# A change to a kernel

A Trainium2 kernel in Tile for eight cores. Each change is traced through the code before it is run; then its result is given, and at the end why.

## The inputs

From the reference program:

~~~python
kernel_name = 'mk_seq_postln_d1_jaxref_r4_5cb9ad'
_drawn_inputs = setup_float32
def setup_float32(seed: int=0):
    np.random.seed(seed)
    _w = jnp.asarray
    def _L0_attn_setup():
        import jax, jax.numpy as jnp
        import numpy as np
        B, S, E, H = (2, 512, 256, 16)
        D = E // H
        key = jax.random.key(0)
        ks = jax.random.split(key, 8)
        hidden_states = jax.random.normal(ks[0], (B, S, E), dtype=jnp.float32)
        Wq = jax.random.normal(ks[1], (E, E), dtype=jnp.float32) * 0.02
        Wk = jax.random.normal(ks[2], (E, E), dtype=jnp.float32) * 0.02
        Wv = jax.random.normal(ks[3], (E, E), dtype=jnp.float32) * 0.02
        bq = jnp.zeros((E,), jnp.float32)
        bk = jnp.zeros((E,), jnp.float32)
        bv = jnp.zeros((E,), jnp.float32)
        eye = jnp.eye(E, dtype=jnp.float32)
        Wfq = eye + jax.random.normal(ks[4], (E, E), dtype=jnp.float32) * 0.02
        Wfk = eye + jax.random.normal(ks[5], (E, E), dtype=jnp.float32) * 0.02
        bfq = jnp.zeros((E,), jnp.float32)
        bfk = jnp.zeros((E,), jnp.float32)
        return dict(hidden_states=hidden_states, Wq=Wq, bq=bq, Wk=Wk, bk=bk, Wv=Wv, bv=bv, Wfq=Wfq, bfq=bfq, Wfk=Wfk, bfk=bfk)
    _L0_attn_in = _L0_attn_setup()
    def _L0_ffn_setup():
        import jax, jax.numpy as jnp
        import numpy as np
        B, S, D, T = (4, 1024, 256, 8)
        key = jax.random.key(0)
        k1, k2, k3, k4 = jax.random.split(key, 4)
        x = jax.random.normal(k1, (B, S, D), dtype=jnp.float32)
        tile_sigs = jax.random.normal(k2, (T, D), dtype=jnp.float32)
        bound = 1.0 / np.sqrt(D)
        W = jax.random.uniform(k3, (T, D, D), minval=-bound, maxval=bound, dtype=jnp.float32)
        b = jax.random.uniform(k4, (T, D), minval=-bound, maxval=bound, dtype=jnp.float32)
        return {'x': x, 'tile_sigs': tile_sigs, 'W': W, 'b': b}
    _L0_ffn_in = _L0_ffn_setup()
    _d = {'L0_attn_hidden_states': _L0_attn_in['hidden_states'], 'L0_attn_Wq': _L0_attn_in['Wq'], 'L0_attn_bq': _L0_attn_in['bq'], 'L0_attn_Wk': _L0_attn_in['Wk'], 'L0_attn_bk': _L0_attn_in['bk'], 'L0_attn_Wv': _L0_attn_in['Wv'], 'L0_attn_bv': _L0_attn_in['bv'], 'L0_attn_Wfq': _L0_attn_in['Wfq'], 'L0_attn_bfq': _L0_attn_in['bfq'], 'L0_attn_Wfk': _L0_attn_in['Wfk'], 'L0_attn_bfk': _L0_attn_in['bfk'], 'L0_ffn_tile_sigs': _L0_ffn_in['tile_sigs'], 'L0_ffn_W': _L0_ffn_in['W'], 'L0_ffn_b': _L0_ffn_in['b']}
    _x0 = _d['L0_attn_hidden_states']
    _d['L0_attn_hidden_states'] = jax.random.normal(jax.random.fold_in(jax.random.key(0), 1), (4, 1024, 256), dtype=_x0.dtype)
    del _x0
    return _d
def setup_float32(seed=0):
    import zlib
    import numpy as np
    out = dict(_drawn_inputs(seed))
    spreads = {'L0_attn_bq': (0.0, 0.8),
     'L0_attn_bk': (0.0, 0.723),
     'L0_attn_bv': (0.0, 0.1),
     'L0_attn_bfq': (0.0, 0.414),
     'L0_attn_bfk': (0.0, 0.8)}
    factors = {'L0_attn_Wq': 3.13, 'L0_attn_Wfq': 3.15}
    for name, (base, spread) in spreads.items():
        noise = np.random.default_rng([zlib.crc32(name.encode()), seed]).standard_normal(out[name].shape)
        drawn = base * np.exp(spread * noise) if base else spread * noise
        out[name] = jnp.asarray(drawn.astype(out[name].dtype))
    for name, factor in factors.items():
        out[name] = (out[name] * factor).astype(out[name].dtype)
    return out
def setup_inputs():
    return {k: jnp.asarray(v).astype(jnp.bfloat16) for k, v in setup_float32(0).items()}
~~~

## The kernel

This version passes the check below.

~~~python
from contextlib import ExitStack
import concourse.bass as bass
from concourse import mybir
from concourse.libnrt import PhysicalAddress, logical_to_physical_core_id
from concourse.replica_groups import get_dma_mask_from_physical
ACT = mybir.ActivationFunctionType
ALU = mybir.AluOpType
AX = mybir.AxisListType
ET = mybir.EngineType
F32 = mybir.dt.float32
BF = mybir.dt.bfloat16
U32 = mybir.dt.uint32
EPS = 1e-5
PSUM = bass.MemoryType.PSUM
GROUPS = [list(range(8))]
def input_shard_spec():
    return {"L0_attn_hidden_states": (("core_a", "core_b"), "hbm", None)}
def kernel(tc, ins, outs):
    nc = tc.nc
    x_d = ins["L0_attn_hidden_states"]
    out_d = outs[0]
    pe, dve, act, pool = nc.tensor, nc.vector, nc.scalar, nc.gpsimd
    with (
        tc.tile_pool(name="const", bufs=1) as cp,
        tc.tile_pool(name="small", bufs=4) as sp,
        tc.tile_pool(name="xmp", bufs=4) as xp,
        tc.tile_pool(name="ps", bufs=4, space=PSUM) as ps,
        ExitStack() as es,
    ):
        def bank(tag, shape, dt=F32):
            return ps.tile(shape, dt, name=tag)
        wfk = cp.tile([128, 2, 256], BF, name="wfk")
        wk = cp.tile([128, 2, 256], BF, name="wk")
        x = cp.tile([128, 4, 256], BF, name="x")
        wv = cp.tile([128, 2, 256], BF, name="wv")
        wfq = cp.tile([128, 2, 256], BF, name="wfq")
        wq = cp.tile([128, 2, 256], BF, name="wq")
        wx = cp.tile([128, 8, 2, 256], BF, name="wx")
        bcol = cp.tile([128, 2, 2], BF, name="bcol")
        browk = cp.tile([1, 256], BF, name="browk")
        browq = cp.tile([128, 256], BF, name="browq")
        sig = cp.tile([128, 256], BF, name="sig")
        bx = cp.tile([128, 256], BF, name="bx")
        every = cp.tile([128, 8, 4, 256], BF, name="every")
        kvx = cp.tile([128, 2, 136], BF, name="kvx")
        ident = cp.tile([128, 128], BF, name="ident")
        ones = cp.tile([128, 256], BF, name="ones")
        biask = cp.tile([128, 256], BF, name="biask")
        biasq = cp.tile([128, 256], BF, name="biasq")
        biasv = cp.tile([128, 256], BF, name="biasv")
        sel = cp.tile([128, 256], BF, name="sel")
        dve.memset(ones[:], 1.0)
        dve.memset(sig[:], 0.0)
        dve.memset(browq[:], 0.0)
        dve.memset(biasv[:], 0.0)
        dve.memset(biask[:], 0.0)
        dve.memset(bx[:], 0.0)
        dve.memset(biasq[:], 0.0)
        dve.memset(sel[:], 0.0)
        dve.memset(sel[:, 64:65], 1.0)
        dve.memset(sel[:, 96:97], 1.0)
        rm = lambda n: ins[n][:, :].rearrange("(o p) m -> p o m", p=128)
        cm = lambda n: ins[n][:, :].rearrange("(p c) e -> p c e", c=2)
        xv = x_d[:, :, :].flatten().rearrange("(p j f) -> p j f", p=128, j=4)
        with tc.manual_schedule(engines={ET.Pool, ET.SP}):
            pool.memset(ident[:], 0.0)
            pool.affine_select(out=ident[:], in_=ident[:], compare_op=ALU.not_equal, fill=1.0, base=0, pattern=[[-1, 128]], channel_multiplier=1)
            pool.dma_start(out=browk[:], in_=ins["L0_attn_bfk"][:].unsqueeze(0))
            pool.dma_start(out=browq[0:1, :], in_=ins["L0_attn_bfq"][:].unsqueeze(0))
            pool.dma_start(out=bcol[:, :, 1], in_=ins["L0_attn_bq"][:].rearrange("(p c) -> p c", c=2))
            nc.scalar.preload_act_table_set("natural_log_exp_and_others")
            nc.sync.dma_start(out=wfk[:], in_=rm("L0_attn_Wfk"))
            nc.scalar.dma_start(out=x[:, 0:2], in_=xv[:, 0:2])
            nc.sync.dma_start(out=wk[:], in_=cm("L0_attn_Wk"))
            nc.scalar.dma_start(out=bcol[:, :, 0], in_=ins["L0_attn_bk"][:].rearrange("(p c) -> p c", c=2))
            nc.sync.dma_start(out=wv[:], in_=rm("L0_attn_Wv"))
            nc.scalar.dma_start(out=x[:, 2:4], in_=xv[:, 2:4])
            nc.sync.dma_start(out=wfq[:], in_=rm("L0_attn_Wfq"))
            nc.sync.dma_start(out=wq[:], in_=cm("L0_attn_Wq"))
            pool.dma_start(out=biasv[0:1, :], in_=ins["L0_attn_bv"][:].unsqueeze(0))
            pool.dma_start(out=sig[0:8, :], in_=ins["L0_ffn_tile_sigs"][:, :])
            pool.dma_start(out=bx[0:8, :], in_=ins["L0_ffn_b"][:, :])
            pool.dma_start(out=bx[32:40, :], in_=ins["L0_ffn_b"][:, :])
            for h in range(4):
                nc.sync.dma_start(
                    out=wx[:, 2 * h : 2 * h + 2], in_=ins["L0_ffn_W"][2 * h : 2 * h + 2, :, :].rearrange("t (c p) e -> p t c e", p=128)
                )
        cc = es.enter_context(tc.collective(replica_groups=GROUPS, shared_outs=[kvx[:], every[:]], sems=6))
        bm = cp.tile([128, 136], BF, name="bm")
        pool.memset(bm[:], 1.0)
        bmv = bm[:, 0:128].rearrange("p (h d) -> p h d", d=16)
        bm8 = bm[:, 128:136]
        pool.affine_select(out=bm8, in_=bm8, compare_op=ALU.is_ge, fill=0.0, base=0, pattern=[[-16, 8]], channel_multiplier=1)
        pool.affine_select(out=bm8, in_=bm8, compare_op=ALU.is_ge, fill=0.0, base=15, pattern=[[16, 8]], channel_multiplier=-1)
        pool.affine_select(out=bmv, in_=bmv, compare_op=ALU.is_ge, fill=0.0, base=0, pattern=[[-16, 8], [0, 16]], channel_multiplier=1)
        pool.affine_select(out=bmv, in_=bmv, compare_op=ALU.is_ge, fill=0.0, base=15, pattern=[[16, 8], [0, 16]], channel_multiplier=-1)
        iota8 = cp.tile([128, 8], F32, name="iota8")
        pool.iota(iota8[:], pattern=[[1, 8]], base=0, channel_multiplier=0, allow_small_or_imprecise_dtypes=True)
        ohp = cp.tile([128, 2, 128], BF, name="ohp")
        pool.memset(ohp[:], 0.0)
        inv256 = cp.tile([128, 1], BF, name="inv256")
        cen0 = cp.tile([128, 128], BF, name="cen0")
        cen1 = cp.tile([128, 128], BF, name="cen1")
        xT = cp.tile([128, 2, 512], BF, name="xT")
        wfkT = cp.tile([128, 2, 256], BF, name="wfkT")
        wfqT = cp.tile([128, 2, 256], BF, name="wfqT")
        rhsk = cp.tile([128, 2, 512], BF, name="rhsk")
        rhsq = cp.tile([128, 2, 256], BF, name="rhsq")
        ek = cp.tile([128, 4, 256], BF, name="ek")
        va = cp.tile([128, 4, 2, 136], BF, name="va")
        kvo = cp.tile([128, 2, 136], BF, name="kvo")
        eq = cp.tile([128, 4, 256], BF, name="eq")
        qT = cp.tile([128, 2, 512], BF, name="qT")
        sgn = cp.tile([128, 256], BF, name="sgn")
        sgnT = cp.tile([128, 2, 8], BF, name="sgnT")
        sgnc = cp.tile([128, 2, 9], BF, name="sgnc")
        attn = cp.tile([128, 4, 256], BF, name="attn")
        hT = cp.tile([128, 4, 2, 128], BF, name="hT")
        attnT = cp.tile([128, 2, 512], BF, name="attnT")
        bx1 = cp.tile([128, 256], BF, name="bx1")
        it = cp.tile([128, 8, 128], BF, name="it")
        bxs = cp.tile([128, 2, 256], BF, name="bxs")
        sq = cp.tile([128, 4, 2, 128], BF, name="sq")
        idxB = cp.tile([128, 512], BF, name="idxB")
        mk = cp.tile([128, 8, 512], BF, name="mk")
        oh = cp.tile([128, 2, 128], BF, name="oh")
        z = cp.tile([128, 4, 256], BF, name="z")
        cen = [cen0, cen1]
        def js(j):
            return slice(j * 128, (j + 1) * 128)
        def wT(tags, src, strided):
            split = len(tags) == 2
            p = [bank(t, [128, 256], BF) for t in tags] if split else bank(tags, [128, 2, 256], BF)
            for c in range(2):
                for o in range(2):
                    blk = src[:, o, bass.DynSlice(c, 128, 2)] if strided else src[:, o, js(c)]
                    pe.transpose(p[c][:, js(o)] if split else p[:, c, js(o)], blk, ident[:])
            return p
        def product(tags, w, wfT):
            split = len(tags) == 2
            p = [bank(t, [128, 256]) for t in tags] if split else bank(tags, [128, 2, 256])
            for i in range(2):
                for c in range(2):
                    pe.matmul(p[i][:] if split else p[:, i, :], w[:, c, js(i)], wfT[:, c, :], start=c == 0, stop=c == 1)
            return p
        def x_T(tag, h):
            p = bank(tag, [128, 2, 256], BF)
            for j in range(2):
                for c in range(2):
                    pe.transpose(p[:, c, js(j)], x[:, 2 * h + j, js(c)], ident[:])
            return p
        pk, nmk, zk, rz, pv_ = [None] * 4, [None] * 4, [None] * 4, [None] * 4, [None] * 4
        def k_mm(tag, j):
            pk[j] = bank(tag, [128, 256])
            for c in range(2):
                pe.matmul(pk[j][:], xT[:, c, js(j)], rhsk[:, c, 0:256], start=c == 0, stop=False)
            pe.matmul(pk[j][:], ones[:, 0:128], biask[:], start=False, stop=True)
        def v_mm(tag, *tiles):
            p = bank(tag, [128, len(tiles), 256])
            for i, j in enumerate(tiles):
                pv_[j] = p[:, i]
                for c in range(2):
                    pe.matmul(pv_[j], xT[:, c, js(j)], rhsk[:, c, 256:512], start=c == 0, stop=False)
                pe.matmul(pv_[j], ones[:, 0:128], biasv[:], start=False, stop=True)
        def k_max(j):
            nmk[j] = sp.tile([128, 1], F32, name="nmk")
            dve.tensor_reduce(nmk[j][:], pk[j][:], AX.X, ALU.max, negate=True)
        def k_exp(j):
            zk[j] = sp.tile([128, 1], F32, name="zk")
            act.activation(ek[:, j, :], pk[j][:], ACT.Exp, bias=nmk[j][:], accum_out=zk[j][:])
        def k_rz(j):
            rz[j] = sp.tile([128, 1], F32, name="rz")
            dve.reciprocal(rz[j][:], zk[j][:])
            pool.tensor_copy(va[:, j, :, 128:136], rz[j][:].unsqueeze(2).to_broadcast([128, 2, 8]))
        def v_scale(j):
            src = pv_[j].rearrange("p (g d) -> p g d", g=2)
            if j < 3:
                dve.tensor_scalar(va[:, j, :, 0:128], src, rz[j][:], None, ALU.mult)
            else:
                act.activation(va[:, j, :, 0:128], src, ACT.Copy, scale=rz[j][:])
        def kv_mm(kv, j):
            for g in range(2):
                pe.matmul(kv[:, g, :], ek[:, j, js(g)], va[:, j, g, :], start=j == 0 and g == 0, stop=j == 3 and g == 1)
        pq, nmq = [None] * 4, [None] * 4
        def q_mm(tag, j):
            pq[j] = bank(tag, [128, 256])
            for c in range(2):
                pe.matmul(pq[j][:], xT[:, c, js(j)], rhsq[:, c, :], start=c == 0, stop=False)
            pe.matmul(pq[j][:], ones[:, 0:128], biasq[:], start=False, stop=True)
        def q_max(j):
            nmq[j] = sp.tile([128, 1], F32, name="nmq")
            dve.tensor_reduce(nmq[j][:], pq[j][:], AX.X, ALU.max, negate=True)
        def q_exp(j):
            act.activation(eq[:, j, :], pq[j][:], ACT.Exp, bias=nmq[j][:])
        def q_T(j, eng):
            p = bank("b", [128, 2, 128], BF)
            for g in range(2):
                pe.transpose(p[:, g, :], eq[:, j, js(g)], ident[:])
            if eng == "v":
                dve.tensor_copy(qT[:, :, js(j)], p[:])
            else:
                act.copy(qT[:, :, js(j)], p[:])
        cx, hb = [None] * 4, [None] * 4
        def ctx(j, src):
            if src is kvo:
                cx[j] = bank("c", [128, 512])
            for g in range(2):
                pe.matmul(cx[j][:, 136 * g : 136 * g + 136], qT[:, g, js(j)], src[:, g, :], start=src is kvo and g == 0, stop=src is kvx and g == 1)
        def h_x(j):
            hb[j] = bank("b", [128, 2, 128])
            for c in range(2):
                pe.matmul(hb[j][:, c, :], x[:, j, js(c)], ident[:], start=c == 0, stop=False)
        def h_attn(j):
            for c in range(2):
                pe.matmul(hb[j][:, c, :], attn[:, j, js(c)], ident[:], start=False, stop=c == 1)
        def h_out(j):
            act.copy(hT[:, j], hb[j][:])
        def scores_x(j):
            for c in range(2):
                pe.matmul(cx[j][:, 272:281], xT[:, c, js(j)], sgnc[:, c, :], start=c == 0, stop=False)
        def scores_attn(j):
            for c in range(2):
                pe.matmul(cx[j][:, 272:281], attnT[:, c, js(j)], sgnc[:, c, :], start=False, stop=c == 1)
        def colsum(p, src, lo, hi):
            pe.matmul(p[:], ident[:], src[:], start=True, stop=False)
            for t in range(lo, hi):
                for c in range(2):
                    pe.matmul(p[:], sel[:, 56 - t : 184 - t], wx[:, t, c, :], start=False, stop=t == hi - 1 and c == 1)
        aT = [None] * 4
        def attn_T(j):
            aT[j] = bank("b", [128, 2, 128], BF)
            for c in range(2):
                pe.transpose(aT[j][:, c, :], attn[:, j, js(c)], ident[:])
        def attn_evac(j):
            act.copy(attnT[:, :, js(j)], aT[j][:])
        rds = [None] * 4
        def attn_den(j):
            rds[j] = sp.tile([128, 2, 8], F32, name="rd")
            dve.reciprocal(rds[j][:], cx[j][:, 0:272].rearrange("p (g n) -> p g n", g=2)[:, :, 128:136])
        def attn_out(j):
            dve.tensor_tensor(
                attn[:, j, :].rearrange("p (g h d) -> p g h d", g=2, d=16),
                cx[j][:, 0:272].rearrange("p (g n) -> p g n", g=2)[:, :, 0:128].rearrange("p g (h d) -> p g h d", d=16),
                rds[j][:].unsqueeze(3).to_broadcast([128, 2, 8, 16]),
                ALU.mult,
            )
        mxs, mis, dis, stds, e2s, oh8s, vbs, lvs, nvs, nmu = ([None] * 4 for _ in range(10))
        def r_max(j):
            mxs[j] = sp.tile([128, 8], F32, name="mx")
            dve.max(mxs[j][:], cx[j][:, 272:280])
        def r_idx(j):
            mis[j] = sp.tile([128, 8], U32, name="mi")
            dve.max_index(mis[j][:], mxs[j][:], cx[j][:, 272:280])
        def r_mean(j):
            if j % 2 == 0:
                nmu[j // 2] = sp.tile([128, 2], F32, name="nmu")
            dve.tensor_scalar(nmu[j // 2][:, j % 2 : j % 2 + 1], cx[j][:, 280:281], -1.0, None, ALU.mult)
        def r_diag(j):
            dis[j] = sp.tile([128, 1], BF, name="di")
            dve.tensor_copy(dis[j][:], mis[j][:, 0:1])
        def r_out(j):
            pi = bank("b", [128, 128])
            pe.matmul(pi[:], dis[j][:].to_broadcast([128, 128]), ident[:], start=True, stop=True)
            act.copy(idxB[:, js(j)], pi[:])
        def std(j):
            act.activation(sq[:, j], hT[:, j], ACT.Square)
        def std_mm(h):
            vbs[h] = bank("b", [128, 2])
            for jj in range(2):
                for c in range(2):
                    pe.matmul(vbs[h][:, jj : jj + 1], sq[:, 2 * h + jj, c], inv256[:], start=c == 0, stop=c == 1)
        def std_var(h):
            ms = sp.tile([128, 2], F32, name="ms")
            dve.tensor_tensor(ms[:], nmu[h][:], nmu[h][:], ALU.mult)
            nv = sp.tile([128, 2], F32, name="nv")
            dve.tensor_tensor(nv[:], ms[:], vbs[h][:], ALU.subtract)
            nvs[h] = sp.tile([128, 2], F32, name="nvs")
            dve.tensor_scalar(nvs[h][:], nv[:], 0.0, EPS, ALU.min, ALU.subtract)
        def std_ln(h):
            lvs[h] = sp.tile([128, 2], F32, name="lvB")
            act.activation(lvs[h][:], nvs[h][:], ACT.Ln, scale=-1.0)
        def std_out(h):
            stds[h] = sp.tile([128, 2], F32, name="std")
            act.activation(stds[h][:], lvs[h][:], ACT.Exp, scale=0.5)
        def idx_f(j):
            oh8s[j] = sp.tile([128, 1], F32, name="idxf")
            pool.tensor_copy(oh8s[j][:], mis[j][:, 0:1])
        def onehot(j):
            h, k = j // 2, j % 2
            for i, v in enumerate((stds[h], nmu[h])):
                pool.tensor_scalar(ohp[:, h, 32 * k + 8 * i : 32 * k + 8 * i + 8], iota8[:], oh8s[j][:], v[:, k : k + 1], ALU.is_equal, ALU.mult)
        def eps2(h):
            e2s[h] = sp.tile([128, 2], F32, name="e2")
            dve.tensor_scalar(e2s[h][:], nvs[h][:], -EPS, None, ALU.mult)
        def onehot_T(h):
            p = bank("b", [128, 128], BF)
            pe.transpose(p[:], ohp[:, h], ident[:])
            act.copy(oh[:, h], p[:])
        def mask(j, t0, t1):
            n = t1 - t0
            dve.tensor_tensor(mk[:, t0:t1, js(j)], idxB[:, js(j)].unsqueeze(1).to_broadcast([128, n, 128]), it[:, t0:t1, :], ALU.is_equal)
        def masked(j, t, n):
            xm = xp.tile([128, n, 2, 128], BF, name=f"xm{n}", bufs=2 if n == 2 else 4)
            dve.tensor_tensor(
                xm[:],
                hT[:, j].unsqueeze(1).to_broadcast([128, n, 2, 128]),
                mk[:, t : t + n, js(j)].unsqueeze(2).to_broadcast([128, n, 2, 128]),
                ALU.mult,
            )
            return j, t, n, xm
        pz = [None] * 4
        def ffn_begin(j):
            pz[j] = bank("c", [128, 256])
            for c in range(2):
                pe.matmul(pz[j][:, js(c)], hT[:, j, c], ident[:], start=c == 0, stop=False)
        def ffn_expert(j, t, n, xm, lo=0, hi=None):
            for k in range(lo, n if hi is None else hi):
                for c in range(2):
                    pe.matmul(pz[j][:], xm[:, k, c], wx[:, t + k, c, :], start=False, stop=False)
        def ffn_end(j):
            pe.matmul(pz[j][:], oh[:, j // 2], bxs[:, j % 2], start=False, stop=True)
        sts, mvs, nms, rss = [None] * 4, [None] * 4, [None] * 4, [None] * 4
        def ln2_st(j):
            sts[j] = sp.tile([128, 6], F32, name="st2")
            dve.bn_stats(sts[j][:], pz[j][:])
        def ln2_aggr(j):
            mvs[j] = sp.tile([128, 2], F32, name="mv2")
            dve.bn_aggr(mvs[j][:], sts[j][:])
        def ln2_neg(j):
            nms[j] = sp.tile([128, 1], F32, name="nm2")
            dve.tensor_scalar(nms[j][:], mvs[j][:, 0:1], -1.0, None, ALU.mult)
        def ln2_rstd(j):
            lv = sp.tile([128, 1], F32, name="lv")
            act.activation(lv[:], mvs[j][:, 1:2], ACT.Ln, bias=e2s[j // 2][:, j % 2 : j % 2 + 1])
            rss[j] = sp.tile([128, 1], F32, name="rs2")
            act.activation(rss[j][:], lv[:], ACT.Exp, scale=-0.5)
        def ln2_out(j):
            if j >= 2:
                dve.tensor_scalar(z[:, j], pz[j][:], mvs[j][:, 0:1], rss[j][:], ALU.subtract, ALU.mult)
            else:
                nmr = sp.tile([128, 1], F32, name="nmr")
                act.activation(nmr[:], nms[j][:], ACT.Copy, scale=rss[j][:])
                act.activation(z[:, j], pz[j][:], ACT.Identity, scale=rss[j][:], bias=nmr[:])
        def mask_pool(j, t0, t1):
            for t in range(t0, t1):
                pool.tensor_scalar(mk[:, t, js(j)], idxB[:, js(j)], float(t), None, ALU.is_equal)
        out_v = out_d[:, :, :].flatten().rearrange("(r p j f) -> p r j f", r=8, p=128, j=4)
        with tc.manual_schedule(engines={ET.PE, ET.DVE, ET.Activation, ET.Pool}):
            dve.memset(inv256[:], 1.0 / 256)
            dve.memset(cen1[:], -1.0 / 256)
            dve.memset(sgnc[:, :, 8:9], 1.0 / 256)
            dve.memset(bxs[:], 0.0)
            dve.tensor_tensor(cen0[:], ident[:], cen1[:], ALU.add)
            junk = bank("c", [128, 512])
            for _ in range(8):
                pe.matmul(junk[:, 0:256], ones[:, 0:128], ones[:], start=True, stop=True)
            p = wT("bb", wfk, True)
            dve.tensor_copy(wfkT[:, 0], p[0][:])
            act.copy(wfkT[:, 1], p[1][:])
            px = x_T("c", 0)
            dve.tensor_copy(xT[:, :, 0:256], px[:])
            p = product("bb", wk, wfkT)
            dve.tensor_copy(rhsk[:, 0, 0:256], p[0][:])
            act.copy(rhsk[:, 1, 0:256], p[1][:])
            pb = bank("c", [128, 256])
            for c in range(2):
                pe.matmul(pb[:], bcol[:, c, 0:1].to_broadcast([128, 128]), wfkT[:, c, :], start=c == 0, stop=c == 1)
            dve.tensor_tensor(biask[0:1, :], pb[0:1, :], browk[:], ALU.add)
            pvt = wT("c", wv, False)
            act.copy(rhsk[:, :, 256:512], pvt[:])
            px = x_T("b", 1)
            dve.tensor_copy(xT[:, :, 256:512], px[:])
            pwq = wT("c", wfq, True)
            act.copy(wfqT[:], pwq[:])
            k_mm("b", 0)
            k_mm("c", 1)
            k_mm("b", 2)
            k_mm("c", 3)
            for j in range(4):
                k_max(j)
                k_exp(j)
            v_mm("b", 0, 1)
            pqw = product("c", wq, wfqT)
            v_mm("b", 2)
            v_mm("c", 3)
            k_rz(0)
            k_rz(1)
            v_scale(0)
            k_rz(2)
            v_scale(1)
            k_rz(3)
            v_scale(2)
            act.copy(rhsq[:], pqw[:])
            v_scale(3)
            pqb = bank("c", [128, 256])
            pe.matmul(pqb[:], ones[:, 0:128], browq[:], start=True, stop=False)
            for c in range(2):
                pe.matmul(pqb[:], bcol[:, c, 1:2].to_broadcast([128, 128]), wfqT[:, c, :], start=False, stop=c == 1)
            act.copy(biasq[0:1, :], pqb[0:1, :])
            act.sign(sgn[:], sig[:])
            P1 = bank("b", [128, 256])
            colsum(P1, bx, 0, 4)
            pgs = bank("b", [128, 2, 8])
            pg = bank("b", [128, 2, 8])
            kv = bank("b", [128, 2, 136])
            for j in range(4):
                kv_mm(kv, j)
            for c in range(2):
                pe.matmul(pgs[:, c, :], sgn[:, js(c)], ident[:, 0:8], start=True, stop=True)
            for j in range(4):
                q_mm("c", j)
            dve.tensor_tensor(kvo[:], kv[:], bm[:].unsqueeze(1).to_broadcast([128, 2, 136]), ALU.mult)
            dve.tensor_copy(sgnT[:], pgs[:])
            act.copy(bx1[:], P1[:])
            s_kv = cc.sems[5]
            for arm in tc.SwitchCoreId([ET.Pool], n=128):
                me = arm.logical % 8
                peer = logical_to_physical_core_id(arm.logical - me + (me ^ 1), arm.node_id_4)
                pa = PhysicalAddress.from_phys(peer, node_id=arm.node_id_4)
                mask_ = get_dma_mask_from_physical(arm.pa.phys, peer)
                cc.remote_dma(kvx[:], kvo[:], remote_sem=s_kv, pid=pa.pnc, routing_id=pa.rid, dma_engine_mask=mask_)
            cc.wait_inc(s_kv, 16, acquire=[kvx[:]])
            pool.tensor_copy(it[:], iota8[:].unsqueeze(2).to_broadcast([128, 8, 128]))
            for c in range(2):
                for i in range(2):
                    pe.matmul(pg[:, c, :], cen[c ^ i][:], sgnT[:, i, :], start=i == 0, stop=i == 1)
            for j in range(3):
                q_max(j)
                q_exp(j)
            q_T(0, "v")
            dve.tensor_copy(sgnc[:, :, 0:8], pg[:])
            q_max(3)
            q_exp(3)
            q_T(1, "v")
            ctx(0, kvo)
            ctx(1, kvo)
            ctx(0, kvx)
            scores_x(0)
            ctx(1, kvx)
            scores_x(1)
            q_T(2, "a")
            q_T(3, "a")
            attn_den(0)
            attn_out(0)
            attn_den(1)
            attn_out(1)
            P2 = bank("b", [128, 256])
            colsum(P2, bx1, 4, 8)
            attn_T(0)
            h_x(0)
            attn_evac(0)
            for k in range(2):
                act.copy(bxs[32 * k : 32 * k + 32, k, :], P2[32 * k : 32 * k + 32, :])
            h_attn(0)
            ctx(2, kvo)
            ctx(2, kvx)
            scores_x(2)
            scores_attn(0)
            attn_T(1)
            h_x(1)
            h_attn(1)
            attn_evac(1)
            h_out(0)
            ctx(3, kvo)
            ctx(3, kvx)
            scores_x(3)
            scores_attn(1)
            r_max(0)
            attn_den(2)
            r_idx(0)
            r_diag(0)
            r_mean(0)
            attn_den(3)
            attn_out(2)
            r_max(1)
            r_idx(1)
            r_diag(1)
            r_mean(1)
            r_out(0)
            ffn_begin(0)
            attn_T(2)
            h_x(2)
            h_attn(2)
            h_out(1)
            attn_evac(2)
            r_out(1)
            mask_pool(0, 6, 8)
            mask(0, 0, 2)
            m = masked(0, 0, 2)
            ffn_expert(*m)
            mask(0, 2, 6)
            m = masked(0, 2, 2)
            attn_out(3)
            scores_attn(2)
            attn_T(3)
            h_x(3)
            h_attn(3)
            attn_evac(3)
            h_out(2)
            std(0)
            idx_f(0)
            idx_f(1)
            mask_pool(1, 4, 8)
            ffn_expert(*m)
            m = masked(0, 4, 4)
            scores_attn(3)
            r_max(2)
            std(1)
            h_out(3)
            ffn_expert(*m)
            r_idx(2)
            r_diag(2)
            r_mean(2)
            mask(1, 0, 4)
            m = masked(1, 0, 4)
            std_mm(0)
            std_var(0)
            std_ln(0)
            r_out(2)
            std_out(0)
            std(2)
            ffn_begin(1)
            ffn_expert(*m)
            r_max(3)
            r_idx(3)
            r_diag(3)
            r_mean(3)
            m = masked(1, 4, 4)
            eps2(0)
            onehot(0)
            onehot(1)
            mask_pool(2, 6, 8)
            r_out(3)
            onehot_T(0)
            std(3)
            mask(2, 0, 4)
            ffn_expert(*m)
            m = masked(2, 0, 4)
            ffn_end(0)
            std_mm(1)
            std_var(1)
            std_ln(1)
            std_out(1)
            ffn_begin(2)
            mask(2, 4, 6)
            for j in (2, 3):
                idx_f(j)
                onehot(j)
            ffn_expert(*m)
            m = masked(2, 4, 4)
            ffn_end(1)
            ffn_expert(*m, 0, 3)
            mask(3, 0, 4)
            ln2_st(0)
            mask(3, 4, 8)
            ln2_aggr(0)
            ln2_rstd(0)
            ln2_neg(0)
            onehot_T(1)
            ffn_expert(*m, 3, 4)
            ln2_out(0)
            m = masked(3, 0, 4)
            ffn_begin(3)
            ffn_expert(*m, 0, 1)
            ffn_end(2)
            ffn_expert(*m, 1, 4)
            ln2_st(1)
            eps2(1)
            ln2_aggr(1)
            ln2_rstd(1)
            m = masked(3, 4, 4)
            ln2_neg(1)
            ln2_out(1)
            ffn_expert(*m)
            ffn_end(3)
            ln2_st(2)
            ln2_aggr(2)
            ln2_rstd(2)
            ln2_out(2)
            ln2_st(3)
            ln2_aggr(3)
            ln2_rstd(3)
            ln2_out(3)
            pieces = [(0, 128, 0), (0, 128, 1), (0, 128, 2), (0, 64, 3), (64, 128, 3)]
            for arm in tc.SwitchCoreId([ET.Pool, ET.SP], n=128):
                me = arm.logical % 8
                base = arm.logical - me
                phys = [logical_to_physical_core_id(base + r, arm.node_id_4) for r in range(8)]
                if me:
                    pa = PhysicalAddress.from_phys(phys[0], node_id=arm.node_id_4)
                    mask_ = get_dma_mask_from_physical(phys[me], phys[0])
                    for i, (lo, hi, j) in enumerate(pieces):
                        cc.remote_dma(every[lo:hi, me, j], z[lo:hi, j], remote_sem=cc.sems[i], pid=pa.pnc, routing_id=pa.rid, dma_engine_mask=mask_)
                else:
                    inc = sum(bin(get_dma_mask_from_physical(phys[r], phys[0])).count("1") for r in range(1, 8))
                    for i, (lo, hi, j) in enumerate(pieces):
                        cc.wait_inc(cc.sems[i], inc, acquire=[every[lo:hi, 1:8, j]])
                        if lo == 0:
                            nc.sync.dma_start(out=out_v[:, 0, j], in_=z[:, j])
                        nc.sync.dma_start(out=out_v[lo:hi, 1:8, j], in_=every[lo:hi, 1:8, j])
~~~

## The check

Each version is built for the chip and then run in the instruction-level simulator with its race detector on. The run must end, and the outputs must be finite and agree with the reference within bounds. A version can fail by a data race, a semaphore race, a deadlock, NaN or inf, wrong values, a read of memory that it has not written, or a refusal by the build. The simulator fills memory that was never written with NaN and refuses most reads of bytes that still belong to an earlier tile. Tile gives a tile its slot at its first write; tiles of one tag take their slots in the order in which the code first writes them, while other ready work may be reordered; a deadlock over slots is found when the kernel is built.

## Change 1, to the kernel above

~~~diff
--- before.py
+++ after.py
@@ -48,7 +48,6 @@
         biask = cp.tile([128, 256], BF, name="biask")
         biasq = cp.tile([128, 256], BF, name="biasq")
         biasv = cp.tile([128, 256], BF, name="biasv")
-        sel = cp.tile([128, 256], BF, name="sel")
         dve.memset(ones[:], 1.0)
         dve.memset(sig[:], 0.0)
         dve.memset(browq[:], 0.0)
@@ -56,9 +55,6 @@
         dve.memset(biask[:], 0.0)
         dve.memset(bx[:], 0.0)
         dve.memset(biasq[:], 0.0)
-        dve.memset(sel[:], 0.0)
-        dve.memset(sel[:, 64:65], 1.0)
-        dve.memset(sel[:, 96:97], 1.0)
         rm = lambda n: ins[n][:, :].rearrange("(o p) m -> p o m", p=128)
         cm = lambda n: ins[n][:, :].rearrange("(p c) e -> p c e", c=2)
         xv = x_d[:, :, :].flatten().rearrange("(p j f) -> p j f", p=128, j=4)
@@ -117,7 +113,7 @@
         attn = cp.tile([128, 4, 256], BF, name="attn")
         hT = cp.tile([128, 4, 2, 128], BF, name="hT")
         attnT = cp.tile([128, 2, 512], BF, name="attnT")
-        bx1 = cp.tile([128, 256], BF, name="bx1")
+        sT = cp.tile([128, 2, 128], BF, name="sT")
         it = cp.tile([128, 8, 128], BF, name="it")
         bxs = cp.tile([128, 2, 256], BF, name="bxs")
         sq = cp.tile([128, 4, 2, 128], BF, name="sq")
@@ -221,11 +217,11 @@
         def scores_attn(j):
             for c in range(2):
                 pe.matmul(cx[j][:, 272:281], attnT[:, c, js(j)], sgnc[:, c, :], start=False, stop=c == 1)
-        def colsum(p, src, lo, hi):
-            pe.matmul(p[:], ident[:], src[:], start=True, stop=False)
-            for t in range(lo, hi):
-                for c in range(2):
-                    pe.matmul(p[:], sel[:, 56 - t : 184 - t], wx[:, t, c, :], start=False, stop=t == hi - 1 and c == 1)
+        def colsum(p):
+            for e in range(2):
+                for t in range(8):
+                    for c in range(2):
+                        pe.matmul(p[:, e, t : t + 1], wx[:, t, c, js(e)], ones[:, 0:1], start=c == 0, stop=c == 1)
         aT = [None] * 4
         def attn_T(j):
             aT[j] = bank("b", [128, 2, 128], BF)
@@ -350,6 +346,7 @@
             dve.memset(cen1[:], -1.0 / 256)
             dve.memset(sgnc[:, :, 8:9], 1.0 / 256)
             dve.memset(bxs[:], 0.0)
+            dve.memset(sT[:], 0.0)
             dve.tensor_tensor(cen0[:], ident[:], cen1[:], ALU.add)
             junk = bank("c", [128, 512])
             for _ in range(8):
@@ -398,8 +395,6 @@
                 pe.matmul(pqb[:], bcol[:, c, 1:2].to_broadcast([128, 128]), wfqT[:, c, :], start=False, stop=c == 1)
             act.copy(biasq[0:1, :], pqb[0:1, :])
             act.sign(sgn[:], sig[:])
-            P1 = bank("b", [128, 256])
-            colsum(P1, bx, 0, 4)
             pgs = bank("b", [128, 2, 8])
             pg = bank("b", [128, 2, 8])
             kv = bank("b", [128, 2, 136])
@@ -411,7 +406,6 @@
                 q_mm("c", j)
             dve.tensor_tensor(kvo[:], kv[:], bm[:].unsqueeze(1).to_broadcast([128, 2, 136]), ALU.mult)
             dve.tensor_copy(sgnT[:], pgs[:])
-            act.copy(bx1[:], P1[:])
             s_kv = cc.sems[5]
             for arm in tc.SwitchCoreId([ET.Pool], n=128):
                 me = arm.logical % 8
@@ -433,9 +427,9 @@
             q_exp(3)
             q_T(1, "v")
             ctx(0, kvo)
-            ctx(1, kvo)
             ctx(0, kvx)
             scores_x(0)
+            ctx(1, kvo)
             ctx(1, kvx)
             scores_x(1)
             q_T(2, "a")
@@ -444,14 +438,17 @@
             attn_out(0)
             attn_den(1)
             attn_out(1)
+            pcs = bank("b", [128, 2, 8])
+            colsum(pcs)
             P2 = bank("b", [128, 256])
-            colsum(P2, bx1, 4, 8)
             attn_T(0)
             h_x(0)
             attn_evac(0)
-            for k in range(2):
-                act.copy(bxs[32 * k : 32 * k + 32, k, :], P2[32 * k : 32 * k + 32, :])
+            dve.tensor_copy(sT[:, :, 0:64].rearrange("p e (k n) -> p e k n", n=32)[:, :, :, 8:16], pcs[:].unsqueeze(2).to_broadcast([128, 2, 2, 8]))
             h_attn(0)
+            pe.matmul(P2[:], ident[:], bx[:], start=True, stop=False)
+            for e in range(2):
+                pe.matmul(P2[:, js(e)], sT[:, e], ident[:], start=False, stop=e == 1)
             ctx(2, kvo)
             ctx(2, kvx)
             scores_x(2)
@@ -461,6 +458,8 @@
             h_attn(1)
             attn_evac(1)
             h_out(0)
+            for k in range(2):
+                act.copy(bxs[32 * k : 32 * k + 32, k, :], P2[32 * k : 32 * k + 32, :])
             ctx(3, kvo)
             ctx(3, kvx)
             scores_x(3)
~~~

### Trace

1. Hunks in order.
 - The constant `sel` and its three memsets go.
 - `bx1` becomes `sT`, [128, 2, 128] BF, 512 bytes per partition.
 - `colsum(p)` now makes 32 matmuls into `p[:, e, t : t + 1]`, with `wx` stationary and `ones[:, 0:1]` moving.
 - `dve.memset(sT[:], 0.0)` opens the scheduled block.
 - `P1`, its `colsum` and `act.copy(bx1...)` go (one tile fewer of tag "b").
 - `ctx(1, kvo)` moves behind `scores_x(0)` (tag "c").
 - `pcs` is a new "b" tile. The first write of `P2` moves behind `h_attn(0)`, and a DVE copy fills `sT` from `pcs`.
 - Two `act.copy` writes of `bxs` move behind `h_out(0)`.

2. Removed names. `sel` was read only in the old `colsum`. `bx1` was written by `act.copy(bx1[:], P1[:])` and read by `colsum(P2, bx1, 4, 8)`; both are gone. `P1` has no other reader. `kvo`, `sgnT`, `kv` and `pgs` keep their writers. Space: `sel` (512 bytes) leaves, and `bx1` and `sT` have equal size, so use falls.

3. Values of the new `colsum`. Layout: `wx` is loaded by `"t (c p) e -> p t c e"`, so `wx[p, t, c, e]` is W[t, 128c+p, e].
 - First trip, e=0, t=0: c=0 has start=True and c=1 adds; column 0 of the bank receives the sum over all 256 rows of W[0] for outputs 0..127, one per partition.
 - Middle, e=1, t=0: `js(1)`, column 8.
 - Last, e=1, t=7: column 15.
 
 All 16 columns are written.

4. Does each start=True damage earlier columns? The Trainium skill's PSUM page says that `first_mm` clears the written bits of the whole bank on the touched quadrants but not the data. A column's two matmuls are adjacent, and no later matmul adds to a finished column. Matmuls start and complete in program order on this engine. The columns keep their sums; this closes.

5. Operand legality. Stationary is `wx[:, t, c, js(e)]`, [128, 128] bf16. Moving is `ones[:, 0:1]`, [128, 1] bf16, filled by `dve.memset(ones[:], 1.0)`. Output is [128, 1] fp32 in PSUM. Both contraction dims are 128 partitions. `std_mm` has the same form with `inv256`, which shows width 1 is accepted by the builder.

6. The `sT` copy. `sT[:, :, 0:64]` split with n=32 gives [128, 2, 2, 32]; taking 8:16 gives [128, 2, 2, 8], columns 8..15 and 40..47 in each e. The source `pcs[:].unsqueeze(2)` broadcast is [128, 2, 2, 8] with step 0 on k. That is three free dims per side, one PSUM input, on VectorE, writing bf16 into SBUF. Columns outside those are zero through `dve.memset(sT[:], 0.0)`, earlier on the same queue. Both are Tile instructions on tracked tiles, so the overlap of memset and copy is a recorded dependency and carries its wait.

7. Contents of `P2`. The first matmul, `ident` against `bx`, starts the bank and writes all 256 columns: `ffn_b` in rows 0..7 and 32..39, zeros elsewhere, since `bx` was memset before its DMAs. Then e=0 computes out[m, n] = sum over k of `sT[k, 0, m] * ident[k, n]` = `sT[n, 0, m]`, so row 8+t holds the column sums of W[t] for outputs 0..127, row 40+t the same; e=1 fills columns 128..255. The old `sel` put its ones at 64-(56-t)=8+t and 96-(56-t)=40+t. The layout agrees.

8. Accumulation flags of `P2`. Bits are set on all 256 columns by the start=True matmul, so both start=False matmuls add. Could another start fall in this bank in between? The PE lines between are only the two `sT` matmuls; `hb[0]` lives in another bank. Only e=1 carries stop; the page states that `last_mm` has no effect on the chip, and `kv_mm` likewise stops only on g=1 while g=0 is read. Rounding: the column sum is rounded to bf16 once in `sT` and goes unchanged into `bxs`; the old path rounded each column sum once too. Precision is no worse.

9. Slots of tag "b" (four). First writes in PE order around the change: `kv`, `pgs`, `pg`, qT0, qT1, qT2, qT3, `pcs`, aT0, hb0, `P2`, aT1, hb1, pi0, aT2, hb2, pi1.
 - qT0 is the fourth beside `kv`, `pgs`, `pg`. qT1 needs `kv` freed (DVE `kvo`), qT2 `pgs` (DVE `sgnT`), qT3 qT0 (its DVE copy, which stands ahead of `sgnc`); these DVE lines wait on PE work before them, and `kvo` on Pool's `bm` too.
 - `pcs` needs `pg` freed, aT0 qT1: `sgnc` and the DVE copy of qT1 precede `attn_den(0)`. hb0 needs qT2 and `P2` needs qT3: ACT copies that precede `attn_evac(0)`.

10. After `P2`: could aT1 or hb1 wait forever? aT1 takes the slot of `pcs`, freed by the DVE copy into `sT`; hb1 takes that of aT0, freed by `attn_evac(0)`. Both are before the second pair of PE matmuls or independent of them. hb0 stays until `h_out(0)`, `P2` until the `bxs` copies, which now follow `h_out(0)`. ACT order is `attn_evac(0)`, `attn_evac(1)`, `h_out(0)`, two `bxs` copies, then the pi0 copy. So pi0 needs aT1 (`attn_evac(1)`) and aT2 needs hb0 (`h_out(0)`). hb2 needs `P2`: those copies wait only on earlier PE work. pi1 needs pi0, whose copy stands before `h_out(1)` on ACT. No cycle.

11. The new PE to DVE round trip. PE: `colsum`, `attn_T(0)`, `h_x(0)`, `h_attn(0)`, `bx` matmul, then a wait for the `sT` copy. DVE before that copy: `attn_den`/`attn_out` of 0 and 1, which read `cx[0]` and `cx[1]`. Both are finished on PE by `scores_x(1)`, ahead of `colsum`. The copy itself waits for `pcs`, ahead of the wait. It closes. `colsum` needs all of `wx`; those loads sit on the SP queue, ahead of the output stage and with no dependence on PE.

12. The moved `ctx(1, kvo)`. `cx[0]` takes the slot of pq0 and `cx[1]` that of pq1, freed by `q_exp(0)` and `q_exp(1)` on ACT. First writes stay cx0, cx1, cx2, cx3. `ctx(0, kvx)` now stalls PE for the peer's data before `ctx(1, kvo)`. Does the peer need anything after it? The send reads `kvo`, made from `kv` earlier on every core, so no. `scores_x(0)` starts in bank cx0 after its ctx sums are complete; `cx[1]` is another bank. `scores_x(1)` likewise follows both ctx calls of 1.

13. `bxs` lines. `bxs` is zeroed by DVE, then rows 0..31 of k=0 and 32..63 of k=1 come from `P2`. The first reader is `ffn_end(0)`, much later in the code, so the read takes the finished bytes. ACT reads of `P2` against PE writes are ordered as one tile's dependency; other live tiles occupy other banks.

14. Weighing. No fault survives. The riskiest new access is the PE wait for `sT` in front of `ctx(2, kvo)`; it closes because `attn_out(1)` and the `pcs` copy depend only on PE lines already issued. The second is the late `P2` holding its slot, closed by the `bxs` copies standing before the pi0 copy on ACT. The forecast is that the version passes.

Verdict before the run: it passes the check (chance of passing: 93 in 100).

### Result

The version passed the check.

## Why change 1 passed

A near version read memory that it had not written, or went out of bounds:

~~~text
concourse.bass_interp.WorkerFailure: Worker process crashed during simulation: 1 (exit code 1), 2 (exit code 1), 5 (exit code 1), 6 (exit code 1)
Worker 1 raised RuntimeError: Attempt to read data for psum tensor b_583 (id: 34) accessed memory that's potentially conflicting with
- b_304 (line 31, id: 17)
- b_540 (line 31, id: 32)
~~~

From that version to this one:

~~~diff
--- before.py
+++ after.py
@@ -446,6 +446,4 @@
             attn_evac(0)
             dve.tensor_copy(sT[:, :, 0:64].rearrange("p e (k n) -> p e k n", n=32)[:, :, :, 8:16], pcs[:].unsqueeze(2).to_broadcast([128, 2, 2, 8]))
-            for k in range(2):
-                act.copy(bxs[32 * k : 32 * k + 32, k, :], P2[32 * k : 32 * k + 32, :])
             h_attn(0)
             pe.matmul(P2[:], ident[:], bx[:], start=True, stop=False)
@@ -461,4 +459,6 @@
             attn_evac(1)
             h_out(0)
+            for k in range(2):
+                act.copy(bxs[32 * k : 32 * k + 32, k, :], P2[32 * k : 32 * k + 32, :])
             ctx(3, kvo)
             ctx(3, kvx)
~~~

The place most easily broken is the life of `P2`, whose first write now comes late. `pe.matmul(P2[:], ident[:], bx[:], start=True, stop=False)` stands after `h_attn(0)`, and the `act.copy(bxs[...], P2[...])` pair comes after `h_out(0)`, so the copies read bytes that this tile's matmuls have written.

In the near version the same pair stood before `h_attn(0)`, ahead of the matmuls that write `P2`. A tile gets its slot at its first write, so at that point in the code `P2` had no contents of its own. The worker refused a read of psum tensor `b_583` because those bytes were "potentially conflicting with" `b_304` and `b_540`, earlier tiles of tag "b". The message does not name the Python variable, but `b_583` is `P2`: the only lines moved between the versions are these reads, and its id, 34, is the place of `P2` in the order in which the code asks for PSUM tiles. The rule, a refused read of bytes still belonging to an earlier tile, comes from the stated check and the message.

The values hold too: `sT` columns 8 to 15 and 40 to 47 carry the sums to the rows of `P2` where `sel` put them, and the `sT` copy waits only on work the PE has already been given.

On a chip. No chip run of this version is shown, and a pass in the simulator leaves that open.

The trace in hindsight. The forecast was right. Steps 1 and 10 decided it: step 1 puts the first write of `P2` behind `h_attn(0)` and the `bxs` copies behind `h_out(0)`, and step 10 has those copies wait only on earlier PE work and stand before the copy of pi0.

Step 1 is inexact in "`dve.memset(sT[:], 0.0)` opens the scheduled block": it is the fifth line of that block, behind four other DVE memsets. Nothing turns on it.



The pass settles the slot order and the width-1 `colsum` for the simulator and build.

To carry over. When the first write of a PSUM tile is moved later, check that every read of it moved behind that write in the code, and that its later release still precedes the tile that needs its slot.
